# A change to a kernel

A Trainium2 kernel in raw Bass. Each change is traced through the code before it is run; then its result is given, and at the end why.

## The inputs

From the reference program:

~~~python
kernel_name = 'mk_flamingo_gated_d1_seqx_r8_1a69ce'
~~~

The reference program's inputs, by name, type and shape:

~~~text
x: float32 [128, 64, 128]
ctx_768: float32 [128, 64, 96]
g_xattn: float32 [1]
g_ffn: float32 [1]
L0_xattn_g_x: float32 [128]
L0_xattn_b_x: float32 [128]
L0_xattn_g_c: float32 [96]
L0_xattn_b_c: float32 [96]
L0_xattn_Wq: float32 [128, 1024]
L0_xattn_Wk: float32 [96, 1024]
L0_xattn_Wv: float32 [96, 1024]
L0_xattn_Wo: float32 [1024, 128]
L0_ffn_router_w: float32 [128, 14]
L0_ffn_w1: float32 [14, 128, 256]
L0_ffn_b1: float32 [14, 256]
L0_ffn_w2: float32 [14, 256, 128]
L0_ffn_b2: float32 [14, 128]
~~~

## The kernel

This version passes the check below. Parts that the changes do not touch are left out, as marked.

~~~python
from contextlib import ExitStack
import concourse.bass as bass
from concourse import mybir
F32 = mybir.dt.float32
F32R = mybir.dt.float32r
BF16 = mybir.dt.bfloat16
I32 = mybir.dt.int32
ALU = mybir.AluOpType
ACT = mybir.ActivationFunctionType
AX = mybir.AxisListType
P = 128
SEQ = 64
DH = 64
EPS = 1e-5
SCALE = float(DH) ** -0.5
RSQRT_SEED = float(0x5F3759DF)
NEWTON = 3
LOOP_FROM, LOOP_TO = 2, 14
RING = 16
SLOTS = 16
PACK = 4
def gated_block_kernel(nc, x, ctx768, g_xattn, g_ffn, g_x, b_x, g_c, b_c, Wq, Wk, Wv, Wo,
                       router_w, w1, b1, w2, b2, out):
    B, N, D = x.shape
    C = ctx768.shape[2]
    INNER = Wq.shape[1]
    H = INNER // DH
    M8 = INNER // P
    HG = H // 4
    E, _, F = w1.shape
    FK = F // P
    TOK = B * N
    GT = 2 * P
    GROUPS = TOK // GT
    PAIRS = TOK // P
    REGION = P + TOK
    ROW = D + D + 2
    TILES = -(-(TOK // P + E - 1) // RING) * RING
    assert E <= SLOTS and RING % PACK == 0
    assert N == SEQ and D == P and GROUPS == 2 * (LOOP_TO + 2)
    rows_dram = nc.dram_tensor("rows_by_expert", [E * REGION + P, ROW], F32, kind="Internal").ap()
    x_t = x.rearrange("b n d -> (b n) d").rearrange("(g j p) d -> g p j d", j=2, p=P)
    c_t = ctx768.rearrange("b n d -> (b n) d").rearrange("(g j p) d -> g p j d", j=2, p=P)
    out_rows = out.rearrange("b n d -> (b n) d")
    with ExitStack() as stack:
        def sb(name, shape, dt=F32):
            return stack.enter_context(nc.sbuf_tensor(name, shape, dt))
        def psum(name, shape):
            return stack.enter_context(nc.psum_tensor(name, shape, F32))
        def sem(name):
            return stack.enter_context(nc.semaphore(name))
        Wq_h, Wq_l = sb("Wq_h", [P, INNER], F32R), sb("Wq_l", [P, INNER], F32R)
        Wk_h, Wk_l = sb("Wk_h", [C, INNER], F32R), sb("Wk_l", [C, INNER], F32R)
        Wv_h, Wv_l = sb("Wv_h", [C, INNER], F32R), sb("Wv_l", [C, INNER], F32R)
        Wo_h, Wo_l = sb("Wo_h", [P, M8, D], F32R), sb("Wo_l", [P, M8, D], F32R)
        w1_sb = sb("w1_sb", [P, SLOTS * F])
        w2_sb = sb("w2_sb", [P, SLOTS * F])
# ... lines 58 to 62 left out
        ident = sb("ident", [P, P])
        before = sb("before", [P, P], BF16)
        ones_b = sb("ones_b", [P, P], BF16)
        zero1 = sb("zero1", [P, 1])
        var_mul, var_add = sb("var_mul", [P, 6]), sb("var_add", [P, 6])
        e_int, e_iota = sb("e_int", [P, 2, E], I32), sb("e_iota", [P, 2, E])
        r_int = sb("r_int", [P, E], I32)
        token = sb("token", [P, 2], I32)
        token_step = sb("token_step", [P, 2], I32)
        x_in, c_in = sb("x_in", [P, 2, 2, D]), sb("c_in", [P, 2, 2, C])
        x_res = sb("x_res", [P, 2, 2, D])
        zx, zc = sb("zx", [P, 2, D]), sb("zc", [P, 2, C])
        xf, cf = sb("xf", [P, GT]), sb("cf", [C, GT])
        XT_h, XT_l = sb("XT_h", [P, 2, GT], F32R), sb("XT_l", [P, 2, GT], F32R)
        CT_h, CT_l = sb("CT_h", [C, 2, GT], F32R), sb("CT_l", [C, 2, GT], F32R)
        QT, KT = sb("QT", [P, 2, M8, GT]), sb("KT", [P, 4, M8, GT])
        V = sb("V", [P, 2, 2, INNER])
        probs = sb("probs", [P, 2, 2 * HG * 2, SEQ])
        row_max, row_sum, row_inv = sb("row_max", [P, 16]), sb("row_sum", [P, 16]), sb("row_inv", [P, 16])
        PTs = sb("PTs", [P, 2, 2, M8, 2, SEQ])
        OT_h, OT_l = sb("OT_h", [P, M8, GT], F32R), sb("OT_l", [P, M8, GT], F32R)
        aT = sb("aT", [P, GT])
        rows = sb("rows", [P, 2, 2, ROW])
        n2T = sb("n2T", [P, GT])
        bn6 = sb("bn6", [P, 6, 6])
        mv = sb("mv", [P, 6, 2])
        nw, nq = sb("nw", [P, 6]), sb("nq", [P, 6])
        rstd, shift = sb("rstd", [P, 6]), sb("shift", [P, 6])
        lmax = sb("lmax", [P, 2])
        dl, el, cand = sb("dl", [P, 2, E]), sb("el", [P, 2, E]), sb("cand", [P, 2, E])
        first, den, inv = sb("first", [P, 2]), sb("den", [P, 2]), sb("inv", [P, 2])
# ... lines 94 to 99 left out
        n_tiles, cum, one14 = sb("n_tiles", [P, E]), sb("cum", [P, E]), sb("one14", [P, E])
        move = sb("move", [P, E])
        past, past_move = sb("past", [P, E]), sb("past_move", [P, E])
        t_int, t_f = sb("t_int", [P, 2], I32), sb("t_f", [P, 2])
        t_expert, t_row, t_base = sb("t_expert", [P, 1]), sb("t_row", [P, 1]), sb("t_base", [P, 1])
        t_cols = sb("t_cols", [P, 2])
        row_tab = sb("row_tab", [1, P], I32)
        packed = sb("packed", [1, P // PACK])
        expert_tab = sb("expert_tab", [1, P // PACK], I32)
        b1_rows = sb("b1_rows", [E * FK, P])
        b1_sb = sb("b1_sb", [P, SLOTS * FK])
        b2_sb = sb("b2_sb", [P, SLOTS * D])
        gelu_warm = sb("gelu_warm", [P, 1])
        tile_token = sb("tile_token", [P, RING], I32)
        QTf = QT[:, :, :, :].rearrange("p a m t -> p (a m t)")
        KTf = KT[:, :, :, :].rearrange("p a m t -> p (a m t)")
        Vf = V[:, :, :, :].rearrange("p a m t -> p (a m t)")
        HALF = M8 * GT
        raw_q, raw_k = QTf[:, HALF:HALF + INNER], QTf[0:C, HALF + INNER:HALF + 2 * INNER]
        raw_v, raw_o = KTf[0:C, HALF:HALF + INNER], KTf[:, HALF + INNER:HALF + 2 * INNER]
        n2_T = [KTf[:, P * i:P * (i + 1)] for i in range(4)]
        hid_T = [KTf[:, 4 * P + F * i:4 * P + F * (i + 1)] for i in range(4)]
        w1_tile = [KTf[:, 4 * P + F * i:4 * P + F * (i + 1)] for i in range(4, 8)]
        half = [Vf, QTf]
        tile_rows = [half[i // (RING // 2)][:, ROW * (i % (RING // 2)):ROW * (i % (RING // 2) + 1)] for i in range(RING)]
        at = ROW * RING // 2
        tile_out = [half[i // (RING // 2)][:, at + D * (i % (RING // 2)):at + D * (i % (RING // 2) + 1)] for i in range(RING)]
        ysum = sb("ysum", [P, D])
        psJ = [psum("psJ0", [P, 512]), psum("psJ1", [P, 512])]
        psM = psum("psM", [P, 512])
        psT = psum("psT", [P, 512])
        psS = psum("psS", [P, 1024])
        psO = psum("psO", [P, 1024])
        s_small, s_ffn, s_bias = sem("s_small"), sem("s_ffn"), sem("s_bias")
        s_zeros = sem("s_zeros")
        s_raw = [sem(f"s_raw{i}") for i in range(4)]
        s_in = [sem("s_in0"), sem("s_in1")]
# ... lines 137 to 142 left out
        s_newton = sem("s_newton")
        s_zm, s_z = sem("s_zm"), sem("s_z")
        s_prep, s_xf = sem("s_prep"), sem("s_xf")
        s_hi, s_lo = sem("s_hi"), sem("s_lo")
        s_job, s_jobev = sem("s_job"), sem("s_jobev")
        s_qk, s_max, s_sub, s_exp = sem("s_qk"), sem("s_max"), sem("s_sub"), sem("s_exp")
        s_sum, s_inv, s_norm = sem("s_sum"), sem("s_inv"), sem("s_norm")
        s_pt, s_ptev = sem("s_pt"), sem("s_ptev")
# ... lines 151 to 172 left out
        NEWT = 3 + 3 * NEWTON + 1
        N_SMALL = 10 * 16
        class Plan:
            def __init__(self, u, k, tail=False):
                self.k, self.j = k, k // 2
                self.odd = k % 2 == 1
                self.g = 2 * u + k // 2
                self.s = 4 * u + k
                self.u = u
                self.fixed = isinstance(u, int)
            def group(self, lag):
                g = self.g - lag
                if self.fixed and not 0 <= g < GROUPS:
                    return None
                return g
            def pair(self, lag):
                s = self.s - lag
                if self.fixed and not 0 <= s < PAIRS:
                    return None
                return s
            def par(self, lag=0):
                return (self.j - lag) % 2
            def uses(self, lag):
                return self.u + (self.j - lag - self.par(lag)) // 2 + 1
        STEPS_U = GROUPS // 2 + 2
        def run(eng, step):
            for u in range(LOOP_FROM):
                for k in range(4):
                    step(Plan(u, k))
            with eng.Fori(LOOP_FROM, LOOP_TO) as u:
                for k in range(4):
                    step(Plan(u, k))
            for u in range(LOOP_TO, STEPS_U):
                for k in range(4):
                    step(Plan(u, k))
        def entries(engine, tab, first, count, most):
            _, values = nc.values_load_multi_w_load_instructions(
                tab[0:1, bass.ds(first, count)], engines=[engine], min_val=0, max_val=most)
            return values
        def ffn_run(eng, engine, ffn):
            def experts(words, i):
                def expert(n):
                    at = PACK + i - n
                    return eng.snap((words[at // PACK] >> (4 * (at % PACK))) & (SLOTS - 1))
                return expert
# ... lines 218 to 229 left out
        def _(sp):
            def load_in(g, par, used):
                sp.dma_start(x_in[:, par, :, :], x_t[g]).then_inc(s_in[par], 16)
                sp.dma_start(c_in[:, par, :, :], c_t[g]).then_inc(s_in[par], 16)
# ... lines 234 to 247 left out
            sp.dma_start(b1_rows[:, :], b1.rearrange("e (k p) -> (e k) p", p=P)).then_inc(s_bias, 16)
            sp.dma_start(b2_sb[:, 0:E * D], b2.rearrange("(a e) d -> a (e d)", a=1).to_broadcast([P, E * D])).then_inc(s_bias, 16)
            sp.wait_ge(s_cc, 3)
            sp.dma_start(rows_dram[0:E * REGION, :].rearrange("(e r) c -> r e c", e=E)[0:P],
                         pad_row[:, :].unsqueeze(1).to_broadcast([P, E, ROW])).then_inc(s_pad, 16)
            sp.dma_start(rows_dram[E * REGION:E * REGION + P, :], pad_row[:, :]).then_inc(s_pad, 16)
            def step(p):
# ... lines 255 to 262 left out
                if now is not None:
                    if not (p.fixed and p.g < 2):
                        sp.wait_ge(s_x2, p.g - 1)
                    sp.dma_start(x_res[:, p.par(), :, :], x_t[b]).then_inc(s_res[p.par()], 16)
# ... lines 267 to 272 left out
            def load_rows(t, r, i, trips):
                if not (isinstance(t, int) and t < RING):
                    sp.wait_ge(f_out, t - RING + 1)
                sp.dma_start(tile_rows[i], rows_dram[bass.ds(r, P), :]).then_inc(f_load[i], 16)
            def load_trip(v):
                for i in range(RING):
                    if i % PACK == 0:
                        starts = entries(mybir.EngineType.SP, row_tab, v * RING + i, PACK, E * REGION)
                    load_rows(v * RING + i, starts[i % PACK], i, v)
# ... lines 282 to 285 left out
        def _(pool):
# ... lines 287 to 295 left out
            pool.memset(var_add[:, 2:6], EPS).then_inc(s_const, 1)
            pool.iota(e_int[:, :, :], pattern=[[0, 2], [1, E]], base=0, channel_multiplier=0).then_inc(s_const, 1)
            pool.iota(r_int[:, :], pattern=[[REGION, E]], base=P, channel_multiplier=0).then_inc(s_const, 1)
            pool.iota(token[:, :], pattern=[[P, 2]], base=0, channel_multiplier=1).then_inc(s_const, 1)
            pool.iota(token_step[:, :], pattern=[[0, 2]], base=GT, channel_multiplier=0).then_inc(s_const, 1)
            pool.iota(t_int[:, 0:1], pattern=[[0, 1]], base=0, channel_multiplier=1).then_inc(s_const, 1)
            pool.iota(t_int[:, 1:2], pattern=[[0, 1]], base=-P, channel_multiplier=-P).then_inc(s_const, 1)
            pool.memset(move[:, :], 2.0 * E * REGION).then_inc(s_const, 1)
            pool.wait_ge(s_const, 17)
            pool.affine_select(out=ident[:, :], in_=ident[:, :], compare_op=ALU.not_equal, fill=1.0, base=0,
                               pattern=[[-1, P]], channel_multiplier=1).then_inc(s_cc, 1)
            pool.affine_select(out=before[:, :], in_=ones_b[:, :], compare_op=ALU.is_gt, fill=0.0, base=0,
                               pattern=[[1, P]], channel_multiplier=-1).then_inc(s_cc, 1)
            pool.iota(pad_row[:, ROW - 1:ROW].bitcast(I32), pattern=[[0, 1]], base=TOK,
                      channel_multiplier=0).then_inc(s_cc, 1)
            pool.memset(PTs[:, :, :, :, :, :].rearrange("p a h m b q -> p (a h m b q)"), 0.0).then_inc(s_zeros, 1)
            def norm_in(p):
                g = p.group(-2)
                if g is None:
                    return
                par = p.par()
                r_x, r_c = (rstd[:, a:a + 2].unsqueeze(2) for a in (0, 2))
                sh_x, sh_c = (shift[:, a:a + 2].unsqueeze(2) for a in (0, 2))
                pool.wait_ge(s_newton, NEWT * (p.g + 3))
                if not (p.fixed and p.g < -1):
                    pool.wait_ge(s_prep, p.g + 2)
                pool.tensor_tensor(zx[:, :, :], x_in[:, par, :, :], r_x.to_broadcast([P, 2, D]),
                                   ALU.mult).then_inc(s_zm, 1)
                pool.tensor_tensor(zc[:, :, :], c_in[:, par, :, :], r_c.to_broadcast([P, 2, C]),
                                   ALU.mult).then_inc(s_zm, 1)
                pool.wait_ge(s_zm, 2 * (p.g + 3))
                pool.tensor_tensor(zx[:, :, :], zx[:, :, :], sh_x.to_broadcast([P, 2, D]), ALU.add).then_inc(s_z, 1)
                pool.tensor_tensor(zc[:, :, :], zc[:, :, :], sh_c.to_broadcast([P, 2, C]), ALU.add).then_inc(s_z, 1)
            def norm_x2(p):
                g = p.group(2)
                if g is None:
                    return
                par = p.par()
                n2 = rows[:, par, :, D:2 * D]
                pool.wait_ge(s_newton, NEWT * (p.g + 3))
                pool.tensor_tensor(n2, rows[:, par, :, 0:D], rstd[:, 4:6].unsqueeze(2).to_broadcast([P, 2, D]),
                                   ALU.mult).then_inc(s_n2m, 1)
                pool.wait_ge(s_n2m, p.g - 1)
                pool.tensor_tensor(n2, n2, shift[:, 4:6].unsqueeze(2).to_broadcast([P, 2, D]),
                                   ALU.add).then_inc(s_n2, 1)
            def split_in(p):
                g = p.group(-2)
                if g is None:
                    return
                par = p.par()
                pool.wait_ge(s_xf, 2 * (p.g + 3))
                if not (p.fixed and p.g < 0):
                    pool.wait_ge(s_job, 12 * (p.g + 1))
                pool.tensor_tensor(XT_h[:, par, :], xf[:, :], zero1[:, :].to_broadcast([P, GT]), ALU.add).then_inc(s_hi, 1)
                pool.tensor_tensor(CT_h[:, par, :], cf[:, :], zero1[0:C, :].to_broadcast([C, GT]), ALU.add).then_inc(s_hi, 1)
                pool.wait_ge(s_hi, 2 * (p.g + 3))
                pool.tensor_tensor(XT_l[:, par, :], xf[:, :], XT_h[:, par, :], ALU.subtract).then_inc(s_lo, 1)
                pool.tensor_tensor(CT_l[:, par, :], cf[:, :], CT_h[:, par, :], ALU.subtract).then_inc(s_lo, 1)
            def send(p):
                g = p.group(3)
# ... lines 356 to 358 left out
                pool.wait_ge(s_route, 6 * (p.g - 2))
                if not (p.fixed and p.g < 4):
                    pool.wait_ge(s_tok, p.g - 3)
                pool.tensor_tensor(rows[:, par, :, ROW - 1].bitcast(I32), token[:, :],
                                   zero1[:, :].bitcast(I32).to_broadcast([P, 2]), ALU.add).then_inc(s_id, 1)
                pool.wait_ge(s_place, 3 * (p.g - 2))
                pool.wait_ge(s_id, p.g - 2)
                pool.tensor_tensor(token[:, :], token[:, :], token_step[:, :], ALU.add).then_inc(s_tok, 1)
                for t in range(2):
                    pool.indirect_dma_start(rows_dram, bass.IndirectOffsetOnAxis(place_i[:, par, t:t + 1], 0),
                                            rows[:, par, t, :], None).then_inc(s_scat[par], 16)
            def step(p):
                if p.odd:
                    split_in(p)
                    send(p)
                else:
                    norm_in(p)
                    norm_x2(p)
            for g in (-2, -1):
                q = Plan(-1, 2 * (g + 2))
                norm_in(q)
                split_in(q)
            run(pool, step)
            def send_out(t, i, trips):
                pool.wait_ge(f_out, t + 1)
                pool.sem_inc(f_send, 1)
                pool.indirect_dma_start(out_rows, bass.IndirectOffsetOnAxis(tile_token[:, i:i + 1], 0),
                                        tile_out[i], None, bounds_check=TOK - 1, oob_is_err=False).then_inc(f_scat[i], 16)
            with pool.Fori(0, TILES // RING) as v:
                for i in range(RING):
                    send_out(v * RING + i, i, v)
            for i in range(RING):
                pool.wait_ge(f_scat[i], 16 * (TILES // RING))
        @block.scalar
        def _(act):
            small = ((gx_col[:, :], g_x.rearrange("(p a) -> p a", a=1)), (bx_col[:, :], b_x.rearrange("(p a) -> p a", a=1)),
                     (gc_col[:, :], g_c.rearrange("(p a) -> p a", a=1)), (bc_col[:, :], b_c.rearrange("(p a) -> p a", a=1)),
                     (gates[:, 0:1], g_xattn.rearrange("(p a) -> p a", a=1).to_broadcast([P, 1])),
                     (gates[:, 1:2], g_ffn.rearrange("(p a) -> p a", a=1).to_broadcast([P, 1])),
                     (rw_sb[:, :], router_w))
            for dst, src in small:
                act.dma_start(dst, src).then_inc(s_small, 16)
            def weight_high(i, dst, raw):
                act.activation(dst, raw, ACT.Copy).then_inc(s_wh, 1)
            def prep(p):
                if p.group(-2) is None:
                    return
                act.wait_ge(s_prep, p.g + 3)
                if not (p.fixed and p.g < -1):
                    act.wait_ge(s_lo, 2 * (p.g + 2))
                act.activation(xf[:, :], psM[:, 0:GT], ACT.Identity, bias=bx_col[:, :], scale=gx_col[:, :]).then_inc(s_xf, 1)
                act.activation(cf[:, :], psM[0:C, GT:2 * GT], ACT.Identity, bias=bc_col[:, :], scale=gc_col[:, :]).then_inc(s_xf, 1)
            def job(p, n):
                if p.group(-1) is None:
                    return
                par = p.par(-1)
                act.wait_ge(s_job, 12 * (p.g + 1) + n + 1)
                if n < 4:
                    dst = QT[:, par, 2 * n:2 * n + 2, :].rearrange("p m t -> p (m t)")
                elif n == 4 or 7 <= n <= 9:
                    m = 0 if n == 4 else n - 6
                    dst = KT[:, par, 2 * m:2 * m + 2, :].rearrange("p m t -> p (m t)")
                else:
                    pr, half = (0, n - 5) if n < 7 else (1, n - 10)
                    dst = V[:, par, pr, 512 * half:512 * half + 512]
                act.activation(dst, psJ[n % 2][:, :], ACT.Copy).then_inc(s_jobev, 1)
            def values_high(p):
                s = p.pair(2)
                if s is None:
                    return
                act.wait_ge(s_pv, p.s - 1)
                dst = OT_h[:, :, (p.k % 2) * P:(p.k % 2 + 1) * P]
                act.activation(dst, psO[:, :].rearrange("p (m t) -> p m t", m=M8), ACT.Copy).then_inc(s_oh, 1)
            def probs_out(p, half):
                if p.pair(1) is None:
                    return
                act.wait_ge(s_pt, 2 * (p.s - 1) + half + 1)
                for b in range(2):
                    part = slice(64 * b, 64 * b + 64)
                    act.activation(PTs[part, (p.k - 1) % 2, half, :, b, :], psT[part, :].rearrange("p (m q) -> p m q", m=M8),
                                   ACT.Copy).then_inc(s_ptev, 1)
            def expo(p):
                if p.pair(0) is None:
                    return
                act.wait_ge(s_sub, p.s + 1)
                act.activation(probs[:, p.k % 2, :, :], probs[:, p.k % 2, :, :], ACT.Exp, scale=SCALE).then_inc(s_exp, 1)
            def attn_out(p):
                if p.group(1) is None:
                    return
                act.wait_ge(s_oproj, p.g)
                act.activation(aT[:, :], psM[:, 0:GT], ACT.Copy, scale=tanhs[:, 0:1]).then_inc(s_aT, 1)
            def norm_T(p):
                if p.group(2) is None:
                    return
                act.wait_ge(s_postb, p.g - 1)
                act.activation(n2T[:, :], psM[:, 0:GT], ACT.Copy).then_inc(s_n2T, 1)
            def route_exp(p):
                if p.group(3) is None:
                    return
                act.wait_ge(s_dl, p.g - 2)
                act.activation(el[:, :, :], dl[:, :, :], ACT.Exp).then_inc(s_el, 1)
            def step(p):
# ... lines 461 to 473 left out
                else:
# ... lines 475 to 482 left out
                    values_high(p)
                    job(p, 5)
                    probs_out(p, 1)
                    job(p, 6)
            for i, (dst, raw) in enumerate(((Wq_h[:, :], raw_q), (Wk_h[:, :], raw_k), (Wv_h[:, :], raw_v),
                                            (Wo_h[:, :, :].rearrange("p m d -> p (m d)"), raw_o))):
                act.wait_ge(s_raw[i], 16)
                weight_high(i, dst, raw)
            act.wait_ge(s_small, 16 * len(small))
            prep(Plan(-1, 0))
            for n in range(12):
                if n == 6:
                    prep(Plan(-1, 2))
                job(Plan(-1, 2), n)
            act.activation(tanhs[:, :], gates[:, :], ACT.Tanh).then_inc(s_tanh, 1)
            act.wait_ge(s_zeros, 1)
            run(act, step)
            def ffn(t, v, i, on, expert):
                if on[2]:
                    e = expert(2)
                    at = [act.snap(e * FK + k) for k in range(FK)]
                if on[0]:
                    act.wait_ge(f_t1, t + 1)
                    act.activation(n2_T[i % 4], psJ[i % 2][:, 0:P], ACT.Copy).then_inc(f_t1ev, 1)
                if on[2]:
                    act.wait_ge(f_w1, t - 1)
                    if not (isinstance(t, int) and t < 6):
                        act.wait_ge(f_w2, t - 5)
                    for k in range(FK):
                        act.activation(hid_T[(i - 2) % 4][:, P * k:P * k + P], (psM, psT)[i % 2][:, P * k:P * k + P], ACT.Gelu,
                                       bias=b1_sb[:, bass.ds(at[k], 1)]).then_inc(f_gelu, 1)
            act.activation(gelu_warm[:, :], zero1[:, :], ACT.Gelu)
            act.wait_ge(s_b1T, 1)
            act.activation(b1_sb[:, 0:E * FK], psT[:, 0:E * FK], ACT.Copy).then_inc(s_b1, 1)
            act.wait_ge(s_b1, 1)
            act.wait_ge(s_tab, 1)
            ffn_run(act, mybir.EngineType.Activation, ffn)
        @block.tensor
        def _(pe):
            misc = [None]
            def misc_free():
                if misc[0] is not None:
                    pe.wait_ge(*misc[0])
            def split3(outs, w_h, w_l, r_h, r_l):
                return [lambda: pe.matmul(outs, w_h, r_h, start=True, stop=False),
                        lambda: pe.matmul(outs, w_h, r_l, start=False, stop=False),
                        lambda: pe.matmul(outs, w_l, r_h, start=False, stop=True)]
            def prep(p):
                if p.group(-2) is None:
                    return
                misc_free()
                pe.wait_ge(s_z, 2 * (p.g + 3))
                for t in range(2):
                    pe.transpose(psM[:, P * t:P * t + P], zx[:, t, :], ident[:, :])
                for t in range(2):
                    last = pe.transpose(psM[0:C, GT + P * t:GT + P * t + P], zc[:, t, :], ident[:, :])
                last.then_inc(s_prep, 1)
                misc[0] = (s_xf, 2 * (p.g + 3))
            def job(p, n, half=None, ahead=None):
                if p.group(-1) is None:
                    if ahead:
                        ahead()
                    return
                par = p.par(-1)
                bank = psJ[n % 2]
                if half != 1:
                    if n == 0:
                        pe.wait_ge(s_lo, 2 * (p.g + 2))
                    if not (p.fixed and 12 * (p.g + 1) + n < 2):
                        pe.wait_ge(s_jobev, 12 * (p.g + 1) + n - 1)
                if n < 5 or 7 <= n <= 9:
                    w_h, w_l, r_h, r_l = (Wq_h, Wq_l, XT_h, XT_l) if n < 4 else (Wk_h, Wk_l, CT_h, CT_l)
                    m0 = 2 * n if n < 4 else 0 if n == 4 else 2 * (n - 6)
                    products = []
                    for i in range(2):
                        cols = slice((m0 + i) * P, (m0 + i + 1) * P)
                        products += split3(bank[:, GT * i:GT * i + GT], w_h[:, cols], w_l[:, cols], r_h[:, par, :], r_l[:, par, :])
                    middle = 3
                else:
                    pr, h = (0, n - 5) if n < 7 else (1, n - 10)
                    tok, cols = slice(pr * P, pr * P + P), slice(512 * h, 512 * h + 512)
                    products = split3(bank[:, :], CT_h[:, par, tok], CT_l[:, par, tok], Wv_h[:, cols], Wv_l[:, cols])
                    middle = 2
                products = {None: products, 0: products[:middle], 1: products[middle:]}[half]
                for product in products[:-1]:
                    product()
                if ahead:
                    ahead()
                last = products[-1]()
                if half != 0:
                    last.then_inc(s_job, 1)
            def scores(p, part_of_4):
                if p.pair(0) is None:
                    return
                tok = (p.k % 2) * P
                for g in range(HG // 4 * part_of_4, HG // 4 * (part_of_4 + 1)):
                    for b in range(2):
                        for c in range(2):
                            for r in range(2):
                                part = slice(64 * r, 64 * r + 64)
                                m = 2 * g + c
                                col = 512 * r + (2 * g + b) * SEQ
                                cols = slice(tok + SEQ * b, tok + SEQ * b + SEQ)
                                last = pe.matmul(psS[64 * c:64 * c + 64, col:col + SEQ],
                                                 QT[part, p.par(), m, cols], KT[part, p.par(), m, cols],
                                                 start=True, stop=True)
                if part_of_4 == 3:
                    last.then_inc(s_qk, 1)
            def value_sums(p, part_of_4):
                if p.pair(2) is None:
                    return
                for m in range(M8 // 4 * part_of_4, M8 // 4 * (part_of_4 + 1)):
                    for h in range(2):
                        head = 2 * m + h
                        last = pe.matmul(psO[64 * h:64 * h + 64, m * P:(m + 1) * P],
                                         V[:, p.par(1), p.k % 2, head * DH:head * DH + DH],
                                         PTs[:, p.k % 2, h, m, :, :].rearrange("p b q -> p (b q)"),
                                         start=True, stop=True)
                if part_of_4 == 3:
                    last.then_inc(s_pv, 1)
            def scores_ready(p):
                s = p.s + 1
                if p.fixed and s >= PAIRS:
                    return
                if not (p.fixed and s < 1):
                    pe.wait_ge(s_sub, s)
                if p.odd:
                    pe.wait_ge(s_jobev, 12 * (p.g + 1) + 10)
            def sums_ready(p):
                if p.pair(2) is None:
                    return
                pe.wait_ge(s_ptev, 4 * (p.s - 1))
                if not (p.fixed and p.s < 3):
                    pe.wait_ge(s_ol, p.s - 2)
            def probs_T(p, half):
                if p.pair(1) is None:
                    return
                if half == 0:
                    pe.wait_ge(s_norm, p.s)
                if not (p.fixed and 2 * (p.s - 1) + half < 1):
                    pe.wait_ge(s_ptev, 4 * (p.s - 1) + 2 * half)
                for g in range(HG):
                    src = probs[:, (p.k - 1) % 2, 8 * half + 2 * g:8 * half + 2 * g + 2, :].rearrange("p b k -> p (b k)")
                    last = pe.transpose(psT[:, P * g:P * g + P], src, ident[:, :])
                last.then_inc(s_pt, 1)
            def out_proj(p, ahead):
                if p.group(1) is None:
# ... lines 630 to 632 left out
                pe.wait_ge(s_oh, 2 * p.g)
                for m in range(M8):
                    pe.matmul(psM[:, 0:GT], Wo_h[:, m, :], OT_h[:, m, :], start=(m == 0), stop=False)
                    pe.matmul(psM[:, 0:GT], Wo_l[:, m, :], OT_h[:, m, :], start=False, stop=False)
                pe.wait_ge(s_ol, 2 * p.g)
                for m in range(M8):
                    if m == M8 - 1:
                        ahead()
                    last = pe.matmul(psM[:, 0:GT], Wo_h[:, m, :], OT_l[:, m, :], start=False, stop=(m == M8 - 1))
                last.then_inc(s_oproj, 1)
                misc[0] = (s_aT, p.g)
            def post_a(p):
                if p.group(2) is None:
                    return
                misc_free()
                pe.wait_ge(s_aT, p.g - 1)
                for t in range(2):
                    last = pe.transpose(psM[:, P * t:P * t + P], aT[:, P * t:P * t + P], ident[:, :])
                last.then_inc(s_posta, 1)
                misc[0] = (s_x2, p.g - 1)
            def post_b(p):
                if p.group(2) is None:
                    return
                misc_free()
                pe.wait_ge(s_n2, p.g - 1)
                for t in range(2):
                    last = pe.transpose(psM[:, P * t:P * t + P], rows[:, p.par(), t, D:2 * D], ident[:, :])
                last.then_inc(s_postb, 1)
                misc[0] = (s_n2T, p.g - 1)
            def router(p):
                if p.group(3) is None:
                    return
                misc_free()
                pe.wait_ge(s_n2T, p.g - 2)
                for t in range(2):
                    last = pe.matmul(psM[:, E * t:E * t + E], n2T[:, P * t:P * t + P], rw_sb[:, :], start=True, stop=True)
                last.then_inc(s_logit, 1)
                misc[0] = (s_dl, p.g - 2)
            def rank(p):
                if p.group(3) is None:
                    return
                misc_free()
                pe.wait_ge(s_hot, p.g - 2)
                pe.matmul(psM[:, 0:E], before[:, :], onehot[:, 0, :], start=True, stop=True)
                pe.matmul(psM[:, E:2 * E], ones_b[:, :], onehot[:, 0, :], start=True, stop=False)
                pe.matmul(psM[:, E:2 * E], before[:, :], onehot[:, 1, :], start=False, stop=True)
                pe.matmul(psM[:, 2 * E:3 * E], ones_b[:, :], onehot[:, 0, :], start=True, stop=False)
                pe.matmul(psM[:, 2 * E:3 * E], ones_b[:, :], onehot[:, 1, :], start=False, stop=True).then_inc(s_rank, 1)
                misc[0] = (s_ranked, p.g - 2)
            def step(p):
# ... lines 683 to 728 left out
                    job(p, 4)
                    probs_T(p, 1)
                    job(p, 5, 0)
                    rank(p)
                    job(p, 5, 1)
                    job(p, 6, ahead=lambda: scores_ready(p))
            pe.wait_ge(s_cc, 2)
            prep(Plan(-1, 0))
            for n in range(12):
                if n in (0, 4, 5):
                    pe.wait_ge(s_wl, (0, 4, 5).index(n) + 1)
                if n == 6:
                    prep(Plan(-1, 2))
                job(Plan(-1, 2), n)
            pe.wait_ge(s_wl, 4)
            pe.wait_ge(s_jobev, 10)
            run(pe, step)
            def ffn(t, v, i, on, expert):
                if on[4]:
                    e = expert(4)
                    at = [pe.snap(e * F + k * D) for k in range(FK)]
                if on[0]:
                    if not (isinstance(t, int) and t < 2):
                        pe.wait_ge(f_t1ev, t - 1)
                    pe.wait_ge(f_load[i], 16 * (v + 1))
                    pe.transpose(psJ[i % 2][:, 0:P], tile_rows[i][:, D:2 * D], ident[:, :]).then_inc(f_t1, 1)
                if on[2]:
                    pe.wait_ge(f_t1ev, t - 1)
                    pe.wait_ge(f_pick, t - 1)
                    if not (isinstance(t, int) and t < 4):
                        pe.wait_ge(f_gelu, FK * (t - 3))
                    for k in range(FK):
                        last = pe.matmul((psM, psT)[i % 2][:, P * k:P * k + P], w1_tile[(i - 2) % 4][:, P * k:P * k + P],
                                         n2_T[(i - 2) % 4], start=True, stop=True)
                    last.then_inc(f_w1, 1)
                if on[4]:
                    o = 512 * (i % 2)
                    pe.wait_ge(f_gelu, FK * (t - 3))
                    if not (isinstance(t, int) and t < 6):
                        pe.wait_ge(f_sum, t - 5)
                    for k in range(FK):
                        last = pe.matmul(psO[:, o:o + D], hid_T[i % 4][:, P * k:P * k + P],
                                         w2_sb[:, bass.ds(at[k], D)], start=(k == 0), stop=(k == FK - 1))
                    last.then_inc(f_w2, 1)
            pe.wait_ge(s_bias, 32)
            pe.wait_ge(s_ptev, 4 * PAIRS)
            pe.transpose(psT[:, 0:E * FK], b1_rows[:, :], ident[0:E * FK, 0:E * FK]).then_inc(s_b1T, 1)
            pe.wait_ge(s_cols, 3)
            for i in range(2):
                last = pe.transpose(psM[0:1, P * i:P * i + P], t_cols[:, i:i + 1], ident[:, :])
            last.then_inc(s_tabT, 1)
            pe.wait_ge(s_ffn, 32)
            pe.wait_ge(s_b1, 1)
# ... lines 782 to 784 left out
        def _(dve):
            def stats_in(p):
                if p.group(-2) is None:
                    return
                par = p.par()
                dve.wait_ge(s_in[par], 32 * p.uses(-2))
                if not (p.fixed and p.g < -1):
                    dve.wait_ge(s_agg, 4 * (p.g + 2))
                for t in range(2):
                    dve.bn_stats(bn6[:, t, :], x_in[:, par, t, :]).then_inc(s_stat, 1)
                for t in range(2):
                    dve.bn_stats(bn6[:, 2 + t, :], c_in[:, par, t, :]).then_inc(s_stat, 1)
            def stats_in_done(p):
                if p.group(-2) is not None:
                    dve.wait_ge(s_stat, 4 * (p.g + 3))
                    if not (p.fixed and p.g < -1):
                        dve.wait_ge(s_newton, NEWT * (p.g + 2))
            def means_in(p):
                if p.group(-2) is None:
                    return
                for t in range(4):
                    dve.bn_aggr(mv[:, t, :], bn6[:, t, :]).then_inc(s_agg, 1)
            def roots(p):
# ... lines 808 to 817 left out
                dve.wait_ge(s_newton, n + 2)
                if not (p.fixed and p.g < -1):
                    if not (p.fixed and p.g + 1 >= GROUPS):
                        dve.wait_ge(s_z, 2 * (p.g + 2))
                if not (p.fixed and not 0 <= p.g - 3 < GROUPS):
                    dve.wait_ge(s_n2, p.g - 2)
                dve.tensor_scalar(rstd[:, :].bitcast(I32), nw[:, :].bitcast(I32), -0.5, RSQRT_SEED,
# ... lines 825 to 831 left out
                    dve.wait_ge(s_newton, n + 2)
                    dve.scalar_tensor_tensor(rstd[:, :], nq[:, :], 1.5, rstd[:, :], ALU.add, ALU.mult).then_inc(s_newton, 1)
                    n += 3
                dve.wait_ge(s_newton, n)
                dve.scalar_tensor_tensor(shift[:, :], mv[:, :, 0], -1.0, rstd[:, :], ALU.mult, ALU.mult).then_inc(s_newton, 1)
            def scores_max(p):
                if p.pair(0) is None:
                    return
                dve.wait_ge(s_qk, p.s + 1)
                dve.tensor_reduce(row_max[:, :], psS[:, :].rearrange("p (n k) -> p n k", k=SEQ), AX.X,
                                  ALU.max).then_inc(s_max, 1)
            def scores_sub(p):
                if p.pair(0) is None:
                    return
                dve.wait_ge(s_max, p.s + 1)
                dve.tensor_tensor(probs[:, p.k % 2, :, :], psS[:, :].rearrange("p (n k) -> p n k", k=SEQ),
                                  row_max[:, :].unsqueeze(2).to_broadcast([P, 16, SEQ]), ALU.subtract).then_inc(s_sub, 1)
            def sums(p):
                if p.pair(0) is None:
                    return
                pr = probs[:, p.k % 2, :, :]
                dve.wait_ge(s_exp, p.s + 1)
                dve.tensor_reduce(row_sum[:, :], pr, AX.X, ALU.add).then_inc(s_sum, 1)
                dve.wait_ge(s_sum, p.s + 1)
                dve.reciprocal(row_inv[:, :], row_sum[:, :]).then_inc(s_inv, 1)
            def normalise(p):
                if p.pair(0) is None:
                    return
                pr = probs[:, p.k % 2, :, :]
                dve.wait_ge(s_inv, p.s + 1)
                dve.tensor_tensor(pr, pr, row_inv[:, :].unsqueeze(2).to_broadcast([P, 16, SEQ]), ALU.mult).then_inc(s_norm, 1)
            def values_low(p):
                if p.pair(2) is None:
                    return
                cols = slice((p.k % 2) * P, (p.k % 2 + 1) * P)
                dve.wait_ge(s_oh, p.s - 1)
                dve.tensor_tensor(OT_l[:, :, cols], psO[:, :].rearrange("p (m t) -> p m t", m=M8), OT_h[:, :, cols],
                                  ALU.subtract).then_inc(s_ol, 1)
            def residual(p):
                if p.group(2) is None:
                    return
                par = p.par()
                dve.wait_ge(s_res[par], 16 * p.uses(2))
                if not (p.fixed and p.g < 4):
                    dve.wait_ge(s_scat[par], 32 * p.uses(4))
                    dve.wait_ge(s_agg2, 2 * (p.g - 2))
                dve.wait_ge(s_posta, p.g - 1)
                dve.tensor_tensor(rows[:, par, :, 0:D], psM[:, 0:GT].rearrange("p (t d) -> p t d", t=2),
                                  x_res[:, par, :, :], ALU.add).then_inc(s_x2, 1)
                dve.wait_ge(s_x2, p.g - 1)
                for t in range(2):
                    dve.bn_stats(bn6[:, 4 + t, :], rows[:, par, t, 0:D]).then_inc(s_stat2, 1)
            def residual_done(p):
                if p.group(2) is not None:
                    dve.wait_ge(s_stat2, 2 * (p.g - 1))
            def means_x2(p):
                if p.group(2) is None:
                    return
                for t in range(2):
                    dve.bn_aggr(mv[:, 4 + t, :], bn6[:, 4 + t, :]).then_inc(s_agg2, 1)
            def route(p):
# ... lines 893 to 899 left out
                dve.tensor_tensor(dl[:, :, :], logits, lmax[:, :].unsqueeze(2).to_broadcast([P, 2, E]),
                                  ALU.subtract).then_inc(s_dl, 1)
                dve.wait_ge(s_dl, p.g - 2)
                dve.tensor_scalar(cand[:, :, :], dl[:, :, :], 0.0, 2.0 * E, ALU.is_lt, ALU.mult).then_inc(s_route, 1)
# ... lines 904 to 910 left out
            def weight(p):
                if p.group(3) is None:
                    return
                n, par = 6 * (p.g - 3), p.par(3)
                dve.wait_ge(s_el, p.g - 2)
                dve.tensor_reduce(den[:, :], el[:, :, :], AX.X, ALU.add).then_inc(s_route, 1)
                dve.wait_ge(s_route, n + 4)
                dve.reciprocal(inv[:, :], den[:, :]).then_inc(s_route, 1)
                dve.wait_ge(s_route, n + 5)
                dve.tensor_scalar(rows[:, par, :, 2 * D], inv[:, :], tanhs[:, 1:2], None, ALU.mult).then_inc(s_route, 1)
            def places(p):
# ... lines 922 to 927 left out
                dve.tensor_tensor(place[:, :, :], psM[:, 0:2 * E].rearrange("p (t e) -> p t e", t=2),
                                  next_row[:, :].unsqueeze(1).to_broadcast([P, 2, E]), ALU.add).then_inc(s_place, 1)
                dve.wait_ge(s_place, n + 1)
                dve.tensor_tensor(next_row[:, :], next_row[:, :], psM[:, 2 * E:3 * E], ALU.add).then_inc(s_ranked, 1)
# ... lines 932 to 964 left out
            for g in (-2, -1):
# ... lines 966 to 970 left out
                for i in (0, 1) if g == -2 else (2, 3):
                    lo, hi, raw = lows[i]
                    dve.wait_ge(s_wh, i + 1)
                    dve.tensor_tensor(lo, raw, hi, ALU.subtract).then_inc(s_wl, 1)
            dve.wait_ge(s_tanh, 1)
            dve.wait_ge(s_link, 1)
            run(dve, step)
            def link(ins, n):
                ins.then_inc(s_link, 1)
                dve.wait_ge(s_link, n)
# ... lines 981 to 985 left out
            dve.tensor_tensor_scan(cum[:, :], one14[:, :], n_tiles[:, :], 0.0, ALU.mult, ALU.add).then_inc(s_link, 1)
            dve.tensor_tensor(move[:, 0:E - 1], next_row[:, 1:E], next_row[:, 0:E - 1], ALU.subtract).then_inc(s_link, 1)
            link(dve.tensor_tensor(t_base[:, :], t_f[:, 1:2], next_row[:, 0:1], ALU.add), 8)
            dve.scalar_tensor_tensor(move[:, :], n_tiles[:, :], float(P), move[:, :], ALU.mult, ALU.add).then_inc(s_link, 1)
# ... lines 990 to 1004 left out
            def ffn(t, v, i, on, expert):
                if on[4]:
                    b2_at = dve.snap(expert(4) * D)
                if on[0]:
                    at = dve.snap(expert(0) * F)
                    if not (isinstance(t, int) and t < 4):
                        dve.wait_ge(f_w1, t - 3)
                    dve.tensor_copy(w1_tile[i % 4], w1_sb[:, bass.ds(at, F)]).then_inc(f_pick, 1)
                if on[4]:
                    r = (i - 4) % RING
                    o = 512 * (i % 2)
                    if not (isinstance(t, int) and t < 5):
                        dve.wait_ge(f_out, t - 4)
                    dve.wait_ge(f_w2, t - 3)
                    dve.tensor_tensor(ysum[:, :], psO[:, o:o + D], b2_sb[:, bass.ds(b2_at, D)], ALU.add).then_inc(f_sum, 1)
                    if not (isinstance(t, int) and t - 4 < RING):
                        dve.wait_ge(f_scat[r], 16 * (v + (i - 4) // RING))
                    dve.tensor_copy(tile_token[:, r:r + 1], tile_rows[r][:, ROW - 1:ROW].bitcast(I32))
                    dve.wait_ge(f_sum, t - 3)
                    dve.scalar_tensor_tensor(tile_out[r], ysum[:, :], tile_rows[r][:, 2 * D:2 * D + 1],
                                             tile_rows[r][:, 0:D], ALU.mult, ALU.add).then_inc(f_out, 1)
# ... lines 1026 to 1029 left out
_INS = ['x', 'ctx_768', 'g_xattn', 'g_ffn', 'L0_xattn_g_x', 'L0_xattn_b_x', 'L0_xattn_g_c', 'L0_xattn_b_c',
        'L0_xattn_Wq', 'L0_xattn_Wk', 'L0_xattn_Wv', 'L0_xattn_Wo', 'L0_ffn_router_w', 'L0_ffn_w1', 'L0_ffn_b1',
        'L0_ffn_w2', 'L0_ffn_b2']
def kernel(**inputs):
# ... lines 1034 to 1039 left out
    for name in _INS:
        a = _np.ascontiguousarray(inputs[name])
        arrays[f"in_{name}_dram"] = a
        args.append(nc.dram_tensor(f"in_{name}_dram", a.shape, _mybir.dt.from_np(a.dtype), kind="ExternalInput").ap())
    shape = tuple(inputs['x'].shape)
    args.append(nc.dram_tensor("out_dram", shape, _mybir.dt.from_np(_np.dtype('float32')), kind="ExternalOutput").ap())
# ... lines 1046 to 1049 left out
~~~

## The check

Each version is built for the chip and then run in the instruction-level simulator with its race detector on. The run must end, and the outputs must be finite and agree with the reference within bounds. A version can fail by a data race, a semaphore race, a deadlock, NaN or inf, wrong values, a read of memory that it has not written, or a refusal by the build. The simulator fills memory that was never written with NaN and refuses most reads of bytes that still belong to an earlier tile.

## Change 1, to the kernel above

~~~diff
--- before.py
+++ after.py
@@ -75,7 +75,8 @@
         xf, cf = sb("xf", [P, GT]), sb("cf", [C, GT])
         XT_h, XT_l = sb("XT_h", [P, 2, GT], F32R), sb("XT_l", [P, 2, GT], F32R)
         CT_h, CT_l = sb("CT_h", [C, 2, GT], F32R), sb("CT_l", [C, 2, GT], F32R)
-        QT, KT = sb("QT", [P, 2, M8, GT]), sb("KT", [P, 4, M8, GT])
+        QT = sb("QT", [P, 2, M8, GT])
+        KT = sb("KT", [P, 2, M8, GT // SEQ, 2, SEQ])
         V = sb("V", [P, 2, 2, INNER])
         probs = sb("probs", [P, 2, 2 * HG * 2, SEQ])
         row_max, row_sum, row_inv = sb("row_max", [P, 16]), sb("row_sum", [P, 16]), sb("row_inv", [P, 16])
@@ -112,11 +113,11 @@
         gelu_warm = sb("gelu_warm", [P, 1])
         tile_token = sb("tile_token", [P, RING], I32)
         QTf = QT[:, :, :, :].rearrange("p a m t -> p (a m t)")
-        KTf = KT[:, :, :, :].rearrange("p a m t -> p (a m t)")
+        KTf = KT[:, :, :, :, :, :].rearrange("p a m s r k -> p (a m s r k)")
         Vf = V[:, :, :, :].rearrange("p a m t -> p (a m t)")
         HALF = M8 * GT
         raw_q, raw_k = QTf[:, HALF:HALF + INNER], QTf[0:C, HALF + INNER:HALF + 2 * INNER]
-        raw_v, raw_o = KTf[0:C, HALF:HALF + INNER], KTf[:, HALF + INNER:HALF + 2 * INNER]
+        raw_v, raw_o = Vf[0:C, HALF:HALF + INNER], Vf[:, HALF + INNER:HALF + 2 * INNER]
         n2_T = [KTf[:, P * i:P * (i + 1)] for i in range(4)]
         hid_T = [KTf[:, 4 * P + F * i:4 * P + F * (i + 1)] for i in range(4)]
         w1_tile = [KTf[:, 4 * P + F * i:4 * P + F * (i + 1)] for i in range(4, 8)]
@@ -308,7 +309,6 @@
                                pattern=[[1, P]], channel_multiplier=-1).then_inc(s_cc, 1)
             pool.iota(pad_row[:, ROW - 1:ROW].bitcast(I32), pattern=[[0, 1]], base=TOK,
                       channel_multiplier=0).then_inc(s_cc, 1)
-            pool.memset(PTs[:, :, :, :, :, :].rearrange("p a h m b q -> p (a h m b q)"), 0.0).then_inc(s_zeros, 1)
             def norm_in(p):
                 g = p.group(-2)
                 if g is None:
@@ -374,10 +374,14 @@
                 else:
                     norm_in(p)
                     norm_x2(p)
-            for g in (-2, -1):
-                q = Plan(-1, 2 * (g + 2))
-                norm_in(q)
-                split_in(q)
+            norm_in(Plan(-1, 0))
+            split_in(Plan(-1, 0))
+            norm_in(Plan(-1, 2))
+            for r in range(2):
+                pool.memset(KT[64 * r:64 * r + 64, :, :, :, 1 - r, :].rearrange("p a m s k -> p (a m s) k"), 0.0).then_inc(s_zeros, 1)
+            split_in(Plan(-1, 2))
+            for b in range(2):
+                pool.memset(PTs[64 * b:64 * b + 64, :, :, :, 1 - b, :].rearrange("p a h m q -> p (a h m) q"), 0.0).then_inc(s_zeros, 1)
             run(pool, step)
             def send_out(t, i, trips):
                 pool.wait_ge(f_out, t + 1)
@@ -417,7 +421,12 @@
                     dst = QT[:, par, 2 * n:2 * n + 2, :].rearrange("p m t -> p (m t)")
                 elif n == 4 or 7 <= n <= 9:
                     m = 0 if n == 4 else n - 6
-                    dst = KT[:, par, 2 * m:2 * m + 2, :].rearrange("p m t -> p (m t)")
+                    for r in range(2):
+                        part = slice(64 * r, 64 * r + 64)
+                        last = act.activation(KT[part, par, 2 * m:2 * m + 2, :, r, :].rearrange("p m s k -> p (m s) k"),
+                                              psJ[n % 2][part, :].rearrange("p (n k) -> p n k", k=SEQ), ACT.Copy)
+                    last.then_inc(s_jobev, 1)
+                    return
                 else:
                     pr, half = (0, n - 5) if n < 7 else (1, n - 10)
                     dst = V[:, par, pr, 512 * half:512 * half + 512]
@@ -432,6 +441,8 @@
             def probs_out(p, half):
                 if p.pair(1) is None:
                     return
+                if p.fixed and p.s == 1:
+                    act.wait_ge(s_zeros, 4)
                 act.wait_ge(s_pt, 2 * (p.s - 1) + half + 1)
                 for b in range(2):
                     part = slice(64 * b, 64 * b + 64)
@@ -495,7 +506,6 @@
                     prep(Plan(-1, 2))
                 job(Plan(-1, 2), n)
             act.activation(tanhs[:, :], gates[:, :], ACT.Tanh).then_inc(s_tanh, 1)
-            act.wait_ge(s_zeros, 1)
             run(act, step)
             def ffn(t, v, i, on, expert):
                 if on[2]:
@@ -574,18 +584,15 @@
             def scores(p, part_of_4):
                 if p.pair(0) is None:
                     return
-                tok = (p.k % 2) * P
                 for g in range(HG // 4 * part_of_4, HG // 4 * (part_of_4 + 1)):
                     for b in range(2):
                         for c in range(2):
-                            for r in range(2):
-                                part = slice(64 * r, 64 * r + 64)
-                                m = 2 * g + c
-                                col = 512 * r + (2 * g + b) * SEQ
-                                cols = slice(tok + SEQ * b, tok + SEQ * b + SEQ)
-                                last = pe.matmul(psS[64 * c:64 * c + 64, col:col + SEQ],
-                                                 QT[part, p.par(), m, cols], KT[part, p.par(), m, cols],
-                                                 start=True, stop=True)
+                            m, seq = 2 * g + c, 2 * (p.k % 2) + b
+                            col = (2 * g + b) * 2 * SEQ
+                            last = pe.matmul(psS[64 * c:64 * c + 64, col:col + 2 * SEQ],
+                                             QT[:, p.par(), m, SEQ * seq:SEQ * seq + SEQ],
+                                             KT[:, p.par(), m, seq, :, :].rearrange("p r k -> p (r k)"),
+                                             start=True, stop=True)
                 if part_of_4 == 3:
                     last.then_inc(s_qk, 1)
             def value_sums(p, part_of_4):
@@ -741,6 +748,7 @@
                     prep(Plan(-1, 2))
                 job(Plan(-1, 2), n)
             pe.wait_ge(s_wl, 4)
+            pe.wait_ge(s_zeros, 2)
             pe.wait_ge(s_jobev, 10)
             run(pe, step)
             def ffn(t, v, i, on, expert):
@@ -844,8 +852,10 @@
                 if p.pair(0) is None:
                     return
                 dve.wait_ge(s_max, p.s + 1)
-                dve.tensor_tensor(probs[:, p.k % 2, :, :], psS[:, :].rearrange("p (n k) -> p n k", k=SEQ),
-                                  row_max[:, :].unsqueeze(2).to_broadcast([P, 16, SEQ]), ALU.subtract).then_inc(s_sub, 1)
+                dve.tensor_tensor(probs[:, p.k % 2, :, :].rearrange("p (r n) k -> p n r k", r=2),
+                                  psS[:, :].rearrange("p (n r k) -> p n r k", r=2, k=SEQ),
+                                  row_max[:, :].rearrange("p (n r) -> p n r", r=2).unsqueeze(3).to_broadcast([P, 8, 2, SEQ]),
+                                  ALU.subtract).then_inc(s_sub, 1)
             def sums(p):
                 if p.pair(0) is None:
                     return
~~~

### Trace

1. The hunks, in order.
- `KT` becomes `[P, 2, M8, 4, 2, SEQ]`; `QT` is unchanged.
- `KTf` is flattened anew; `raw_v` and `raw_o` move into `Vf`.
- The whole-`PTs` memset goes.
- The Pool prologue gains two `KT` and two `PTs` memsets, so `s_zeros` counts to 4.
- ScalarE `job` writes `KT` with two copies and one `s_jobev` increment.
- `probs_out` waits `s_zeros >= 4` at `p.s == 1`; `act.wait_ge(s_zeros, 1)` goes.
- `scores` uses 128-row matmuls, 128 columns each, into `psS`.
- TensorE waits `s_zeros >= 2` before `run`.
- `scores_sub` gets three free dims on each operand.

2. Sizes. `psO` holds 1024 columns read as `m=M8` blocks of `P`, so `M8 = 8`, `INNER = 1024`, `H = 16`, `HG = 4`, `HALF = 2048`. Old `KT`: 4·8·256 = 8192 floats a partition. New: 2·8·4·2·64 = 8192. SBUF use and the FFN views `n2_T`, `hid_T`, `w1_tile` of `KTf` keep their extents.

3. Do the raw weights fit in `V`, and does a `V` write hit them early? `Vf` has 4096 floats; `raw_v` is 2048..3071 and `raw_o` 3072..4095, which is parity 1. The prologue `job(Plan(-1, 2), n)` has `j = 1`, `par(-1) = 0`, so it writes 0..2047 only. Parity 1 is first written for group 1 inside `run`, after `act.wait_ge(s_job, ...)` on a matmul that TensorE issues after `pe.wait_ge(s_wl, 4)`. The four `s_wl` increments come from the subtractions that read `raw`, each behind `s_wh`. Both readers of `raw` are therefore complete. The loads into `raw_v` and `raw_o` and the list `lows` are left out.

4. The `KT` copy. `psJ` holds `bank[:, GT*i:GT*i+GT]` for two values of `m`, so column = 256·i + 64·s + k, eight blocks of 64. The destination `(m s)` has strides 512 and 128 with four `s`, which merge into eight blocks at step 128. Jobs 4, 7, 8, 9 give `m` ranges 0:2, 2:4, 4:6, 6:8. Partitions 0..63 fill `r = 0` and partitions 64..127 fill `r = 1`. PSUM source and SBUF destination are legal for ScalarE.

5. The `KT` memsets. For `r = 0`: partitions 0..63, slot 1; for `r = 1`: partitions 64..127, slot 0; both parities. `(a m s)` has strides 4096, 512, 128 and merges into 64 blocks. The target is SBUF. With step 4, every byte that `scores` reads is written under the name `KT`.

6. Do the memsets race with the ScalarE copies? Prologue job 4 depends on `s_lo >= 2` from `split_in(Plan(-1, 0))`, which precedes the memsets; jobs 7 to 9 depend on `s_z >= 4`, also earlier. No semaphore orders the two writers. In partition 0 ScalarE writes floats 0..63, 128..191 and so on, Pool writes 64..127, 192..255. In partitions 64..127 the roles swap. No byte is shared, so this is not two accesses to the same memory. Nothing else printed writes `KT` before the FFN phase, since the raw weights have left it.

7. `pe.wait_ge(s_zeros, 2)`: can the `PTs` memsets supply the count? Between the pairs stands `split_in(Plan(-1, 2))` with `pool.wait_ge(s_hi, 4)`, met by Pool instructions issued after the `KT` memsets. The Trainium skill, "GPSIMD Engine Reference", states that each core works through the instructions in turn and that completion needs all eight cores with writes drained. A later Pool instruction completing on all cores thus follows the `KT` memsets, and the `PTs` memsets start only after that wait. The first two increments are the `KT` ones.

8. A cycle? `split_in(Plan(-1, 2))` waits `s_xf >= 4`, which needs ScalarE's second `prep`, which needs `s_prep >= 2` and `s_lo >= 2`. TensorE gives `s_prep` 2 at `n == 6` after `s_z >= 4`, which Pool posts before the memsets. With `p.g = -1` the `s_job` wait is skipped. All four memsets precede `run(pool, step)`, so neither new wait depends on TensorE or ScalarE progress past it.

9. `PTs`. The memsets clear slot `1 - b` on partitions `64b..64b+63`; `probs_out` writes slot `b`; together they cover the tile. `p.s == 1` is `Plan(0, 1)`, fixed because `LOOP_FROM = 2`, and it is the first step where `pair(1)` is not None. The first `value_sums`, at `s = 2`, is guarded by `sums_ready` with `s_ptev >= 4`, posted by copies that follow `act.wait_ge(s_zeros, 4)`. That chain replaces the removed wait, and 4 is the full count. The calls in `step` are partly left out.

10. One increment for two copies. The count per job stays 1: `s_jobev` is 12 after the prologue, and `scores_ready` at `g = 0` still waits 12 + 10 = 22, job 9 of group 1; in the last group that scores follow, `g = 30`, it waits 382. The `r = 0` copy carries no increment. TensorE reuses `psJ[n % 2]` and reads `KT` on the increment of the `r = 1` copy alone. The Trainium skill, "PSUM — Partial Sum Buffer", calls the ScalarE queue strict FIFO; on completion order for ScalarE the Trainium skill does not say. The two copies have equal size and run through one in-order queue, so no schedule with the first finishing last can be shown from the code. This remains a possible race, not a demonstrated one.

11. `scores` by numbers. `g = 0, b = 0`: `col = 0`; `g = 1, b = 1`: 384..511, the end of bank 0; `g = 3, b = 1`: 896..1023. No output crosses a bank. `lhsT` is 128 × 64, `rhs` is 128 × 128 contiguous, output 64 partitions at 0 or 64. Output column 64r + k sums over all 128 partitions, but slot `r` is zero outside partitions `64r..64r+63`, leaving head `r` alone; `QT` is finite, so the zeros add nothing. `seq = 2*(k % 2) + b` equals the old `(tok + SEQ*b) / SEQ`. Every matmul has `start=True, stop=True`, so cleared written-bits harm no open sum. Only column tiles remain, which may share a bank. Reuse of `psS` still waits on `s_sub`.

12. `scores_sub`. `psS` block index is 2n + r with n = 2g + b; `row_max` is reduced in that order and read as `(n r)`. `probs` is written at 8r + n, the old position `(512r + 64n) / 64`, so `probs_T` with `8 * half + 2 * g` reads the same data. One tensor input is in PSUM, one in SBUF; three free dims each, shapes `[P, 8, 2, 64]` agree.

13. Reuse of `KT`. Parity `par(-1)` was last read by the scores of the group two earlier, which precede the job's matmuls on TensorE; matmuls complete in program order and the copy waits on `s_job`. The zero slots are never rewritten before the FFN phase.

14. Weighing. No fault is certain on any schedule. Two possible ones remain, both of kind B: the unincremented first `KT` copy (step 10), then the unordered but byte-disjoint Pool and ScalarE writes to `KT` (step 6). The riskiest new access is the 128-partition read of `KT` in `scores`, closed by `pe.wait_ge(s_zeros, 2)` for the zeros and the `s_jobev` waits for the keys. The version is expected to pass.

Verdict before the run: it passes the check (chance of passing: 76 in 100).

### Result

The version failed with a data race.

~~~text
RaceCondition: Serialization hazard (Pool instruction with Q7 core 4 writing SBUF partitions 64-79 then Pool instruction with Q7 core 0 writing SBUF partitions 64-79): the earlier instruction is Pool instruction #37 and engine Pool is only synchronized with Pool instructions through #35 when the current instruction issues; two Q7 cores both reading, or both writing, the same 16 SBUF partitions at the same time can corrupt data and hang the Pool engine (seen on trn2 hardware). Make the Pool engine wait for the earlier instruction's completion before it issues the current one.
Earlier instruction:
I-737 :  PL TensorTensor out=[dt.float32@zc_set:[[192, 128], [1, 192]]] in=[dt.float32@zc_set:[[192, 128], [1, 192]], dt.float32@shift_set+2:[[6, 128], [1, 2], [0, 96]]] op=AluOpType.add  update:S[s_z]++1
Current instruction:
I-739 :  PL Memset out=[dt.float32@KT_set+524288:[[8192, 64], [128, 64], [1, 64]]] mode=Const constant=0  update:S[s_zeros]++1
~~~

## Trying a fix

The earlier instruction, Pool #37, is the `zc` add of `norm_in(Plan(-1, 2))`; Pool is synchronized only through #35, the `zc` multiply covered by `pool.wait_ge(s_zm, 4)`. The current instruction is the `KT` memset with `r = 1`. Cores count from the operand's start partition, so core 0 writes partitions 64-79 there, while core 4 writes them in the add. The change's partition-64 memsets brought this about. The same slip stands at three more places: the `r = 1` memset before `XT_h` in `split_in`, the `XT_l` and `CT_l` subtractions before the `PTs` memset with `b = 1`, and that memset before `run`'s first `zx` multiply. A repair needs a completion wait at each switch: `s_z` 4, `s_zeros` 2, `s_lo` 4, `s_zeros` 4. Whole-tile `KT` memsets here could overwrite ScalarE's keys.

~~~diff
--- before.py
+++ after.py
@@ -378,9 +378,13 @@
             split_in(Plan(-1, 0))
             norm_in(Plan(-1, 2))
+            pool.wait_ge(s_z, 4)
             for r in range(2):
                 pool.memset(KT[64 * r:64 * r + 64, :, :, :, 1 - r, :].rearrange("p a m s k -> p (a m s) k"), 0.0).then_inc(s_zeros, 1)
+            pool.wait_ge(s_zeros, 2)
             split_in(Plan(-1, 2))
+            pool.wait_ge(s_lo, 4)
             for b in range(2):
                 pool.memset(PTs[64 * b:64 * b + 64, :, :, :, 1 - b, :].rearrange("p a h m q -> p (a h m) q"), 0.0).then_inc(s_zeros, 1)
+            pool.wait_ge(s_zeros, 4)
             run(pool, step)
             def send_out(t, i, trips):
~~~

Each switch between operands starting at partition 0 and at 64 now has a wait on the last Pool work before it. All four waits count Pool's own earlier increments, two per call or per memset pair, so they add no cycle. `s_zeros` 3 and 4 follow the wait for 2, which also settles TensorE's wait. What remains is the unordered but byte-disjoint `KT` writes of Pool and ScalarE, and left-out lines; a pass is likely. Chance of passing: 86 in 100.

The patched version passed the check.

One sentence above goes too far: no wait stands between the two memsets of a pair, where the start partition changes from 0 to 64. None is needed there, because cores 0 to 3 write partitions 0-63 in the first and 64-127 in the second, so no 16 partitions are written by two cores. The run confirms that the four waits together satisfy the check; none was tested alone, and the patched version was not run on a chip. The patch cures the fault and keeps all of the change. It gives up any overlap between Pool's prologue arithmetic and the memsets at the four waits. No other printed Pool compute operand starts at partition 64, so the code shows no further place to mend.

## Why change 1 failed

The rule comes from the message: two Q7 cores must not both read, or both write, the same 16 partitions at once, shared bytes or not. Before change 1, every printed Pool compute operand started at partition 0, so each partition kept one core. The Trainium skill, "GPSIMD Engine Reference", warns that consecutive Pool instructions are no barrier between cores. On trn2, whether the cores meet depends on timing.

The trace in hindsight. No step compared the partitions of the new memsets with those of the Pool instructions around them. Step 5 recorded "for `r = 1`: partitions 64..127" and went on to check that "The target is SBUF" and that every byte read is written. Step 6 tested only ScalarE and took "No byte is shared" to settle the matter. Step 7 cited the GpSimd page for completion order and passed over its warning that cores run ahead into the next instruction.

The printed code showed both facts: `KT[64 * r:64 * r + 64, ...]` with `r = 1` is the first printed Pool write starting at partition 64, and no wait stands between the `s_z` increments and the loop. Step 14 listed two possible faults and missed the one that the check refuses. The counts of steps 2, 4, 11 and 12 hold on recount.

Both possible faults that step 14 ranked, the unincremented `KT` copy and the disjoint Pool and ScalarE writes, remain as written in the patched version; its pass shows that the check accepts them.

To carry over. When a change puts Pool compute instructions with different start partitions near each other, work out which core serves each 16 partitions in each of them. Where two cores would both read, or both write, the same 16 partitions, check that Pool waits for the earlier instruction's completion before it issues the later one, even where the tensors differ.
